# A change to a kernel

A Trainium2 kernel in raw Bass for eight cores. Each change is traced through the code before it is run; then its result is given, and at the end why.

## The inputs

From the reference program:

~~~python
kernel_name = 'mk_seq_postln_d1_jaxref_1024_da2124'
def setup_inputs(seed: int = 0):
    np.random.seed(seed)
    _w = jnp.asarray
    def _L0_attn_setup():
        import jax, jax.numpy as jnp
        import numpy as np
        B, T = (4, 2048)
        D_MODEL = 1024
        N_HEADS = 8
        HEAD_DIM = 256
        KV_LRANK = 64
        def _orthogonalize_per_head(w):
            chunks = w.reshape(N_HEADS, HEAD_DIM, D_MODEL)
            def ns(m):
                A = m @ m.T
                Bm = 1.5 * jnp.eye(HEAD_DIM, dtype=m.dtype) - 0.5 * A
                return Bm @ m
            return jax.vmap(ns)(chunks).reshape(w.shape)
        key = jax.random.key(seed)
        ks = jax.random.split(key, 6)
        def lin(k, out_dim, in_dim):
            bound = 1.0 / np.sqrt(in_dim)
            return jax.random.uniform(k, (out_dim, in_dim), jnp.float32, -bound, bound)
        Wq = _orthogonalize_per_head(lin(ks[0], N_HEADS * HEAD_DIM, D_MODEL))
        return {'x': jax.random.normal(ks[1], (B, T, D_MODEL), jnp.float32), 'Wq': Wq, 'Wkv_down': lin(ks[2], KV_LRANK, D_MODEL), 'Wk_up': lin(ks[3], N_HEADS * HEAD_DIM, KV_LRANK), 'Wv_up': lin(ks[4], N_HEADS * HEAD_DIM, KV_LRANK), 'Wo': lin(ks[5], D_MODEL, N_HEADS * HEAD_DIM)}
    _L0_attn_in = _L0_attn_setup()
    def _L0_ffn_setup():
        import jax, jax.numpy as jnp
        import numpy as np
        NUM_EXPERTS = 8
        EXPERT_CAPACITY = 2.0
        DIM = 1024
        HIDDEN_DIM = 4096
        key = jax.random.key(seed)
        k_x, k_g, k_w1, k_w2 = jax.random.split(key, 4)
        n, t, d, f, e = (8, 1024, DIM, HIDDEN_DIM, NUM_EXPERTS)
        x = jax.random.normal(k_x, (n, t, d), dtype=jnp.float32)
        gate_w = jax.random.normal(k_g, (e, d), dtype=jnp.float32) * 0.02
        w1 = jax.random.normal(k_w1, (e, d, f), dtype=jnp.float32) * 0.02
        w2 = jax.random.normal(k_w2, (e, f, d), dtype=jnp.float32) * 0.02
        return {'x': x, 'gate_w': gate_w, 'w1': w1, 'w2': w2}
    _L0_ffn_in = _L0_ffn_setup()
    _d = {
        "L0_attn_x": _L0_attn_in["x"],
        "L0_attn_Wq": _L0_attn_in["Wq"],
        "L0_attn_Wkv_down": _L0_attn_in["Wkv_down"],
        "L0_attn_Wk_up": _L0_attn_in["Wk_up"],
        "L0_attn_Wv_up": _L0_attn_in["Wv_up"],
        "L0_attn_Wo": _L0_attn_in["Wo"],
        "L0_ffn_gate_w": _L0_ffn_in["gate_w"],
        "L0_ffn_w1": _L0_ffn_in["w1"],
        "L0_ffn_w2": _L0_ffn_in["w2"],
    }
    _x0 = _d["L0_attn_x"]
    _d["L0_attn_x"] = jax.random.normal(jax.random.fold_in(jax.random.key(seed), 1), (16, 2048, 1024), dtype=_x0.dtype)
    del _x0
    return _d
~~~

## The kernel

This version passes the check below. Parts that the changes do not touch are left out, as marked.

~~~python
from contextlib import ExitStack
import numpy as np
import concourse.bass as bass
import concourse.mybir as mybir
from concourse.bass_utils import run_bass_kernel_spmd
from concourse.bass import IndirectOffsetOnAxis
F32 = mybir.dt.float32
BF16 = mybir.dt.bfloat16
U32 = mybir.dt.uint32
AF = mybir.ActivationFunctionType
ALU = mybir.AluOpType
AX = mybir.AxisListType
NB = 2
T = 2048
# ... lines 15 to 21 left out
NBE = NB * NE
RPB = 32
NR = NB * RPB
NIT = NE * NB
NRAD = 15
EPS = 1e-5
BASE = 16512
KB = 1024
NZ = NB * 16
DIG0 = 43
def head(r):
    return r % H
def block(r):
# ... lines 35 to 48 stand in the diff
    for m in range(1, NR // 2):
        if s == q_step(m):
            return ("q", m)
    for i in range(NZ_LOOP):
        if s == z_step(i):
            return ("z", i)
    if s == 8:
# ... lines 56 to 63 stand in the diff
        return ("wt", 2)
    if s == 9:
        return ("g", 0)
    if 18 <= s <= 21:
        return ("lt", s - 18)
# ... lines 69 to 85 left out
def number_slots():
    no, act, dve = {}, [], []
    for s in range(-LEAD, NR):
        for j in range(8):
            for key, job in ((("x", s, 1), first_job(s) if j == first_at(s) else None),
                             (("x", s, 2), second_job(s) if j == 5 else None),
                             (("max", s, j), ("max", j) if s + LEAD < NR else None)):
                if job is not None:
# ... lines 94 to 97 left out
SLOT, ACT_AT, DVE_AT = number_slots()
def build():
    nc = bass.Bass("TRN2", target_bir_lowering=False)
    st = ExitStack()
    x_d = nc.dram_tensor("x", [NB, T, D], F32, kind="ExternalInput").ap()
    xT_d = nc.dram_tensor("xT", [NB, D, T], F32, kind="ExternalInput").ap()
# ... lines 104 to 112 left out
    dig_d = nc.dram_tensor("dig", [128, NRAD, 3], U32, kind="ExternalInput").ap()
    out_d = nc.dram_tensor("out", [NB, T, D], F32, kind="ExternalOutput").ap()
    xg_d = [nc.dram_tensor(f"xg{b}", [T, D], BF16, kind="Internal").ap() for b in range(NB)]
    ffna_d = [nc.dram_tensor(f"ffna{b}", [T, D], F32, kind="Internal").ap() for b in range(NB)]
    def sem(name):
        return st.enter_context(nc.semaphore(name))
    s_pj, s_p1, s_tt, s_s, s_pv = sem("s_pj"), sem("s_p1"), sem("s_tt"), sem("s_s"), sem("s_pv")
    s_z, s_ct, s_px, s_ij, s_xt, s_h, s_y = (sem("s_z"), sem("s_ct"), sem("s_px"), sem("s_ij"), sem("s_xt"),
                                             sem("s_h"), sem("s_y"))
    s_own, s_init, s_pjv, s_lz, s_p1v = sem("s_own"), sem("s_init"), sem("s_pjv"), sem("s_lz"), sem("s_p1v")
    s_neg, s_tc, s_nrm, s_zs, s_zd = sem("s_neg"), sem("s_tc"), sem("s_nrm"), sem("s_zs"), sem("s_zd")
# ... lines 124 to 130 left out
    s_qz, s_x1, s_own_g, s_val, s_l2d = sem("s_qz"), sem("s_x1"), sem("s_own_g"), sem("s_val"), sem("s_l2d")
# ... lines 132 to 136 left out
    s_mr = [sem(f"s_mr{i}") for i in range(2)]
# ... lines 138 to 151 left out
    def at(name, shape, dtype, off):
        return nc.alloc_sbuf_tensor_at(name, shape, dtype, offset=off).ap()
    R1 = BASE
    R2 = R1 + 16 * KB
    R3 = R2 + 32 * KB
    R4 = R3 + 32 * KB
    R5 = R4 + 16 * KB
    R7 = R5 + 32 * KB
    R8 = R7 + 32 * KB
    R9 = R8 + 16 * KB
    RK = R9 + 16 * KB
    W1_AT = (R2, R2 + 16 * KB, R4, R1)
    w1_sb = [at(f"w1p{p}", [128, 8, 1024], BF16, W1_AT[p]) for p in range(4)]
    w2_sb = [at(f"w2h{dc}", [128, 32, 512], BF16, (R3, R7)[dc]) for dc in range(2)]
    hT_sb = at("hT", [128, 32, 512], BF16, R5)
    y_sb = at("y", [128, 4, D], F32, R8)
    xinT_sb = at("xinT", [128, 8, 512], BF16, R9)
    xn_sb = at("xn", [128, 4, D], BF16, R9 + 8 * KB)
    rows_sb = at("rows", [128, 4, D], F32, R9)
    l2_sb = [at(f"l2_{n}", [128, D], F32, W1_AT[n // 4] + n % 4 * 4 * KB) for n in range(16)]
    xT_sb = [at(f"xTs{b}", [128, 8, T], BF16, (R2, R3)[b]) for b in range(NB)]
# ... lines 173 to 179 stand in the diff
    E_sb = at("E", [128, 8, 512], BF16, R5 + 22 * KB)
    rS_sb = [at(f"rS{i}", [128, 512], F32, (R5 + 30 * KB, R8)[i]) for i in range(2)]
    oT_sb = at("oT", [128, 4, T], BF16, R7)
    zt_sb = at("zt", [128, 2, D], F32, R7 + 16 * KB)
    zx_sb = at("zx", [128, 2, D], F32, R5 + 22 * KB)
    woT_sb = at("woTs", [128, 8, 512], BF16, R7 + 16 * KB)
    xt_sb = at("xt", [128, 2, D], F32, R7 + 24 * KB)
    junk_sb = at("junk", [128, D], BF16, R8 + 2 * KB)
    wg_sb = at("wg", [128, 4, 1032], BF16, R8 + 4 * KB)
    A_sb = at("A", [128, 8, 512], BF16, R9)
    wv_sb = at("wvs", [128, 16, 128], BF16, R9 + 8 * KB)
    wkg_sb = at("wkg", [128, 8, 72], BF16, R9 + 12 * KB)
    off = [RK]
    def keep(name, shape, dtype, size):
        o = off[0]
        off[0] += (size + 31) // 32 * 32
        return at(name, shape, dtype, o)
    id_sb = keep("ids", [128, 128], BF16, 256)
    up_sb = keep("ups", [128, 128], BF16, 256)
    io_sb = keep("ios", [128, 128], BF16, 256)
    one_sb = keep("ones", [128, 128], BF16, 256)
    pt_sb = keep("pts", [128, 16, 2], F32, 128)
    dig_sb = keep("digs", [128, NRAD, 3], U32, 180)
    smk_sb = keep("smk", [128, NE, 16], F32, 512)
    lg_sb = keep("lg", [128, 32, NE], F32, 1024)
    P_sb = keep("P", [128, NBE, 16], F32, 1024)
    val_sb = keep("val", [128, NBE, 16, 5], BF16, 2560)
    lo_sb = keep("lo", [128, NBE, 16], BF16, 512)
    hi_sb = keep("hi", [128, NBE, 16], BF16, 512)
    ix_sb = keep("ix", [128, NBE, 4], U32, 256)
    g_sb = keep("g", [128, NBE, 4], F32, 256)
    B_sb = keep("B", [128, 16, 128], BF16, 4096)
    m4_sb = keep("m4", [128, 16, 4], BF16, 128)
    R_sb = keep("R", [128, 16, 4, 5], BF16, 640)
    ixf_sb = keep("ixf", [128, 4, 5], F32, 80)
    s1_sb = keep("s1", [128, 32, 2], F32, 256)
    ssq_sb = keep("ssq", [128, 32], F32, 128)
    mean_sb = keep("mean", [128, 32], F32, 128)
    rstd_sb = keep("rstd", [128, 32], F32, 128)
    nmr_sb = keep("nmr", [128, 32], F32, 128)
# ... lines 220 to 228 stand in the diff
    mh_sb = keep("mh", [128, 1], F32, 4)
    ixo_sb = keep("ixo", [128, 4], U32, 16)
    cand_sb, cmp_sb, bsel_sb, part_sb, gt_sb, eq_sb, inc_sb, exc_sb = [], [], [], [], [], [], [], []
    need_sb, pos_sb, tmp_sb, tm2_sb, pex_sb, gsel_sb, res_sb = [], [], [], [], [], [], []
    for b in range(NB):
        base = (R1, R9 + 8 * KB)[b]
# ... lines 235 to 249 left out
    ps_t = st.enter_context(nc.psum_tensor("ps", [128, 4096], F32))
    ps = [ps_t[:, q * 512:(q + 1) * 512] for q in range(8)]
    pw = [ps_t[:, 1024:2048], ps_t[:, 2048:3072]]
    psb = [ps[q].bitcast(BF16) for q in range(8)]
# ... lines 254 to 265 left out
    def column(it):
        return it % NB * NE + it // NB
    flat = "p a b -> p (a b)"
    with nc.Block() as blk:
        @blk.tensor
        def tensor_prog(t):
            def key_weights(bank, p):
                t.wait_ge(s_wq[p], 16)
                for c in range(8):
                    for h in range(2):
                        for k in range(2):
                            mm = t.matmul(bank[:, c * 128 + h * 64:c * 128 + (h + 1) * 64],
                                          wq_sb[:, p * 4 + h * 2 + k, c * 128:(c + 1) * 128],
                                          wk_sb[:, p * 4 + h * 2 + k, :], start=(k == 0), stop=(k == 1))
                return mm
            def queries(bank, m):
                p, qc, b = m % 4, m // 4 % 4, m // 16
                for k in range(8):
                    mm = t.matmul(bank, A_sb[:, k, p * 128:(p + 1) * 128], xT_sb[b][:, k, qc * 512:(qc + 1) * 512],
                                  start=(k == 0), stop=(k == 7))
                return mm
            def latents(u, k):
                t.wait_ge(s_xT0[u][k], 16)
                for i in range(2):
                    c0 = u * 1024 + i * 512
                    mm = t.matmul(ps[2 - 2 * u + i][0:72, :], wkg_sb[:, k, :], xT_sb[0][:, k, c0:c0 + 512],
                                  start=(k == 0), stop=(k == 7))
                if k == 7:
                    mm.then_inc(s_pj, 1)
                for tq in range(8):
                    tp = u * 8 + tq
                    mm = t.matmul(ps[4 + tp // 4][:, tp % 4 * 72:(tp % 4 + 1) * 72],
                                  xT_sb[0][:, k, tp * 128:(tp + 1) * 128], wkg_sb[:, k, :],
                                  start=(k == 0 and tp % 4 == 0), stop=(k == 7 and tp % 4 == 3))
                    if k == 7 and tp % 4 == 3:
                        mm.then_inc(s_pj, 1)
            t.wait_ge(s_sm, 2 * 16)
            key_weights(pw[0], 0).then_inc(s_pj, 1)
            t.wait_ge(s_init, 13)
# ... lines 305 to 307 left out
            t.wait_ge(s_pjv, 1)
            queries(ps[4], 0).then_inc(s_pj, 1)
            t.wait_ge(s_pja, 4)
            t.wait_ge(s_pjv, 3)
            t.wait_ge(s_lz, 1)
            t.wait_ge(s_qz, 1)
            def free_slot(n):
                if n >= 2:
                    t.wait_ge(s_p1v, DVE_AT[n - 2])
                    t.wait_ge(s_p1a, ACT_AT[n - 2])
            def emptied(n):
                t.wait_ge(s_p1v, DVE_AT[n])
                t.wait_ge(s_p1a, ACT_AT[n])
            def gate_product(bank, i):
                tp = i % 16
                for p in range(4):
                    mm = t.matmul(bank, oT_sb[:, p, tp * 128:(tp + 1) * 128], wg_sb[:, p, 1024:1032], start=(p == 0),
                                  stop=(p == 3))
                return mm
            def output_tile(bank, i):
                tp = i % 16
                for p in range(4):
                    lhs = oT_sb[:, p, tp * 128:(tp + 1) * 128]
                    t.matmul(bank[:, 0:512], lhs, wg_sb[:, p, 0:512], start=(p == 0), stop=(p == 3))
                    mm = t.matmul(bank[:, 512:1024], lhs, wg_sb[:, p, 512:1024], start=(p == 0), stop=(p == 3))
                return mm
            def side_job(s, which, job):
                n = SLOT[("x", s, which)]
                kind, i = job
                bank = pw[n % 2]
# ... lines 338 to 344 stand in the diff
                elif kind == "a":
                    mm = key_weights(bank, i)
                elif kind == "wo":
                    t.wait_ge(s_wo[i], 16)
                    t.wait_ge(s_wv, 16)
                    for dc in range(2):
                        for k in range(4):
                            mm = t.matmul(bank[:, dc * 512:(dc + 1) * 512], wv_sb[:, 4 * i + k, :],
                                          wo_sb[:, 4 * i + k, dc * 512:(dc + 1) * 512], start=(k == 0), stop=(k == 3))
                elif kind == "wt":
                    emptied(SLOT[("x", 7, 2)])
                    for p in (i, i + 1):
                        for c in range(8):
                            mm = t.transpose(psb[2 + n % 2 * 2 + p % 2][:, c * 128:(c + 1) * 128],
                                             wg_sb[:, p, c * 128:(c + 1) * 128], id_sb[:, :])
                elif kind == "g":
                    emptied(SLOT[("x", 8, 2)])
# ... lines 362 to 365 left out
                    for c in range(8):
                        mm = t.matmul(bank[:, 32:40], one_sb[:, :], wkg_sb[:, c, 64:72], start=(c == 0), stop=(c == 7))
                elif kind == "lt":
                    t.wait_ge(s_xT1, 8 * 16)
                    for k in range(8):
                        mm = t.matmul(bank[0:72, 0:512], wkg_sb[:, k, :], xT_sb[1][:, k, i * 512:(i + 1) * 512],
                                      start=(k == 0), stop=(k == 7))
                elif kind == "nt":
                    for tq in range(4):
                        tp = i * 4 + tq
                        for k in range(8):
                            mm = t.matmul(bank[:, tq * 72:(tq + 1) * 72], xT_sb[1][:, k, tp * 128:(tp + 1) * 128],
                                          wkg_sb[:, k, :], start=(k == 0), stop=(k == 7))
                else:
                    t.wait_ge(s_nrm, 8 * (i // 4 + 1))
                    if i == 0:
                        emptied(SLOT[("x", 9, 2)])
                    mm = output_tile(bank, i)
                mm.then_inc(s_p1, 1)
            def selection(b, i, bank):
                if i < NRAD:
                    t.wait_ge(s_par, b * NRAD + i + 1)
                    t.matmul(bank[:, 320:344], one_sb[:, :], part_sb[b][:, i % 2, :], start=True,
                             stop=True).then_inc(s_ct, 1)
                elif i == NRAD:
# ... lines 391 to 399 left out
                    t.matmul(bank[:, 384:512], one_sb[:, :], exc_sb[b][:, :], start=False,
                             stop=True).then_inc(s_ct, 1)
            def pv(n):
                g, kp = n // 16, n % 16
                h, b = head(g), batch(g)
# ... lines 405 to 411 stand in the diff
                        t.wait_ge(s_ix, 1)
                t.wait_ge(s_exp, n + 1)
                t.matmul(ps[6 + g % 2], lv_sb[b][:, kp, 64:192] if h % 2 == 0 else lv_sb[b][:, kp, 0:128],
                         E_sb[:, n % 8, :], start=(kp == 0), stop=(kp == 15)).then_inc(s_pv, 1)
            def slot_list(it, bank):
                t.wait_ge(s_bm, it + 1)
                t.wait_ge(s_ix, it)
                for tp in range(16):
                    mm = t.matmul(bank[:, 64:84], B_sb[:, tp, :], R_sb[:, tp, :, :].rearrange("p a v -> p (a v)"),
                                  start=(tp == 0), stop=(tp == 15))
                mm.then_inc(s_ij, 1)
            for s in range(-LEAD, NR):
                r2 = s + LEAD
                if r2 < NR and r2 >= 4:
                    emptied(SLOT[("x", q_step(r2 // 2), 1)])
                if r2 == RPB:
                    emptied(SLOT[("x", 25, 2)])
                    t.wait_ge(s_lz, 3)
                if s == 1 - LEAD:
                    t.wait_ge(s_pja, 6)
                    t.wait_ge(s_lz, 2)
                for kp in range(16):
                    if kp == 2 * first_at(s) and first_job(s) is not None:
# ... lines 435 to 459 stand in the diff
                            gate_product(side[:, 256:264], first_job(s)[1]).then_inc(s_z, 1)
# ... lines 461 to 479 stand in the diff
            pv(NR * 16 - 2)
            pv(NR * 16 - 1)
            def turn_rows(it, a):
                n = it * 4 + a
                t.wait_ge(s_gx[a], (it + 1) * 16)
                if n >= 2:
                    t.wait_ge(s_xe, n - 1)
                for c in range(8):
                    mm = t.transpose(psb[5 + n % 2][:, c * 128:(c + 1) * 128], xn_sb[:, a, c * 128:(c + 1) * 128],
                                     id_sb[:, :])
                mm.then_inc(s_xt, 1)
# ... lines 491 to 497 left out
            def between(p):
                if p < 8:
                    selection(1, 7 + p, ps[7])
                elif p == 8:
                    selection(1, NRAD, ps[7])
                elif p == 10:
                    t.wait_ge(s_cv, 2 * NRAD + 3)
                    selection(1, NRAD + 1, ps[7])
                elif p == 12:
                    t.wait_ge(s_cv, 2 * NRAD + 4)
                    slot_list(1, ps[7])
# ... lines 509 to 513 left out
            t.wait_ge(s_exp, NR * 16)
            t.wait_ge(s_p1v, DVE_AT[-1])
            t.wait_ge(s_p1a, ACT_AT[-1])
            t.wait_ge(s_nrm, NR - 1)
            for a in range(4):
                turn_rows(0, a)
            for it in range(NIT):
                e = it // NB
                t.wait_ge(s_xe, (it + 1) * 4)
                for j in range(32):
# ... lines 524 to 528 left out
                    for k in range(8):
                        mm = t.matmul(ps[n % 3], w1_sb[j // 8][:, k, (j % 8) * 128:(j % 8 + 1) * 128],
                                      xinT_sb[:, k, :], start=(k == 0), stop=(k == 7))
                    mm.then_inc(s_h, 1)
                    if it == 0 and j in (1, 4, 7, 10):
                        if j == 1:
                            t.wait_ge(s_nrm, NR)
# ... lines 536 to 538 left out
                    if it == 1 and j == 4:
                        slot_list(2, ps[7])
                    if it > 0 and j == 16 and it + 2 < NIT:
                        slot_list(it + 2, ps[7])
                t.wait_ge(s_zs, NZ - NZ_LOOP)
                for i in range(8):
# ... lines 545 to 552 left out
                    for fc in range(32):
# ... lines 554 to 557 left out
                        mm = t.matmul(ps[3 + n % 2], hT_sb[:, fc, sp * 128:(sp + 1) * 128], w2_sb[dc][:, fc, :],
                                      start=(fc == 0), stop=(fc == 31))
                    mm.then_inc(s_y, 1)
# ... lines 561 to 565 left out
        def vector_prog(v):
            n_own = [0]
            def own(inst):
                n_own[0] += 1
                inst.then_inc(s_own, 1)
                v.wait_ge(s_own, n_own[0])
            v.memset(one_sb[:, :], 1.0).then_inc(s_init, 1)
# ... lines 573 to 582 stand in the diff
            v.memset(smk_sb[:, :, 0:1], 0.0).then_inc(s_init, 1)
            def natural(bank, b, i):
                nat = bank[:, 0:288].rearrange("p (a m) -> p a m", a=4)
                v.tensor_copy(lv_sb[b][:, i * 4:(i + 1) * 4, 64:128], nat[:, :, 0:64])
                return v.tensor_copy(lg_sb[:, b * 16 + i * 4:b * 16 + (i + 1) * 4, :], nat[:, :, 64:72])
            for i in range(2):
# ... lines 589 to 597 stand in the diff
                v.tensor_tensor(out=oT_sb[half(h), h // 2, qc * 512:(qc + 1) * 512], in0=ps[6 + g % 2][half(h), :],
                                in1=rS_sb[g % 2][half(h), :], op=ALU.mult).then_inc(s_nrm, 1)
            def residual(i, banks):
                u = i % 2
                v.wait_ge(s_xl[u], (i // 2 + 1) * 16)
# ... lines 603 to 613 left out
            def moments(i):
                own(v.tensor_scalar(out=mean_sb[:, i:i + 1], in0=s1_sb[:, i, 0:1], scalar1=s1_sb[:, i, 1:2],
                                    scalar2=-1.0 / D, op0=ALU.add, op1=ALU.mult))
                v.wait_ge(s_sq, i + 1)
                v.scalar_tensor_tensor(out=var_sb[:, i:i + 1], in0=mean_sb[:, i:i + 1], scalar=mean_sb[:, i:i + 1],
                                       in1=ssq_sb[:, i:i + 1], op0=ALU.mult, op1=ALU.subtract).then_inc(s_var, 1)
            def gate_shift(b):
                lg = lg_sb[:, b * 16:(b + 1) * 16, :]
                full = [128, 16, NE]
                own(v.tensor_tensor(out=pex_sb[b][:, :, :],
                                    in0=mean_sb[:, b * 16:(b + 1) * 16].unsqueeze(2).to_broadcast(full),
                                    in1=sg_sb[:, :].unsqueeze(1).to_broadcast(full), op=ALU.mult))
                own(v.tensor_tensor(out=lg, in0=lg, in1=pex_sb[b][:, :, :], op=ALU.add))
            def gate_norm(b):
                lg = lg_sb[:, b * 16:(b + 1) * 16, :]
                full = [128, 16, NE]
                v.wait_ge(s_rd, (b + 1) * 16)
                own(v.tensor_tensor(out=lg, in0=lg, in1=rstd_sb[:, b * 16:(b + 1) * 16].unsqueeze(2).to_broadcast(full),
                                    op=ALU.mult))
                own(v.reduce_max(sm_sb[:, 0, :], lg, axis=AX.X))
                v.tensor_tensor(out=lg, in0=lg, in1=sm_sb[:, 0, :].unsqueeze(2).to_broadcast(full),
                                op=ALU.subtract).then_inc(s_lg, 1)
            def gate_scale(b):
                v.wait_ge(s_gex, b + 1)
                own(v.reduce_sum(sm_sb[:, 0, :], pex_sb[b][:, :, :], axis=AX.X))
# ... lines 639 to 644 left out
            def digit_try(b, i):
                wide = [128, NE, 3, 16]
                own(v.tensor_tensor(out=cand_sb[b][:, :, :],
                                    in0=bsel_sb[b][:, i % 2, :, 0:1].bitcast(U32).to_broadcast([128, NE, 3]),
                                    in1=dig_sb[:, i, :].unsqueeze(1).to_broadcast([128, NE, 3]), op=ALU.bitwise_or))
                own(v.tensor_tensor(out=cmp_sb[b][:, :, :, :],
                                    in0=P_sb[:, b * NE:(b + 1) * NE, :].unsqueeze(2).to_broadcast(wide),
                                    in1=cand_sb[b][:, :, :].bitcast(F32).unsqueeze(3).to_broadcast(wide),
                                    op=ALU.is_ge))
                with nc.allow_low_precision(reason="counts up to 16 are exact"):
                    v.reduce_sum(part_sb[b][:, i % 2, :], cmp_sb[b][:, :, :, :], axis=AX.X).then_inc(s_par, 1)
            def digit_take(b, i, bank):
                v.wait_ge(s_ct, b * (NRAD + 2) + i + 1)
# ... lines 658 to 661 left out
                v.wait_ge(s_cv, b * (NRAD + 2) + i + 1)
                own(v.reduce_max(bsel_sb[b][:, (i + 1) % 2, :, 0:1], bsel_sb[b][:, i % 2, :, :], axis=AX.X))
# ... lines 664 to 668 left out
            def ties(b):
                P = P_sb[:, b * NE:(b + 1) * NE, :]
                thr = bsel_sb[b][:, NRAD % 2, :, 0:1].to_broadcast([128, NE, 16])
                own(v.tensor_tensor(out=gt_sb[b][:, :, :], in0=P, in1=thr, op=ALU.is_gt))
                with nc.allow_low_precision(reason="counts up to 16 are exact"):
                    v.reduce_sum(part_sb[b][:, 1, 0:NE], gt_sb[b][:, :, :], axis=AX.X).then_inc(s_eq, 1)
                own(v.tensor_tensor(out=eq_sb[b][:, :, :], in0=P, in1=thr, op=ALU.is_equal))
                earlier(b, eq_sb[b][:, :, :], s_eq)
            def chosen(b, bank):
                gsel = gsel_sb[b][:, :, :]
                v.wait_ge(s_ct, b * (NRAD + 2) + NRAD + 1)
# ... lines 680 to 684 left out
                v.wait_ge(s_cv, b * (NRAD + 2) + NRAD + 1)
# ... lines 686 to 688 left out
            def positions(b, bank):
                v.wait_ge(s_ct, (b + 1) * (NRAD + 2))
                v.tensor_copy(pos_sb[b][:, :], bank[:, 384:512]).then_inc(s_cv, 1)
            def places(b):
                pos, tmp, tm2 = pos_sb[b][:, :], tmp_sb[b][:, :], tm2_sb[b][:, :]
                v.wait_ge(s_cv, (b + 1) * (NRAD + 2))
# ... lines 695 to 703 left out
            def slot_masks(it):
                c = column(it)
                v.wait_ge(s_val, it % NB + 1)
# ... lines 707 to 722 left out
                                       op0=ALU.mult, op1=ALU.add).then_inc(s_ix, 1)
            def side_job(s, which, job):
                n = SLOT[("x", s, which)]
                kind, i = job
                bank = pw[n % 2]
# ... lines 728 to 734 stand in the diff
                    v.tensor_copy(woT_sb[:, :, (i + 1) * 128:(i + 2) * 128],
                                  psb[3 + n % 2 * 2].rearrange("p (c q) -> p c q", c=8)).then_inc(s_p1v, 1)
                elif kind == "g":
                    v.tensor_copy(sg_sb[:, :], bank[:, 32:40])
                    v.tensor_copy(wg_sb[:, :, 1024:1032],
                                  bank[:, 0:32].rearrange("p (a e) -> p a e", a=4)).then_inc(s_p1v, 1)
                elif kind == "nt":
                    natural(bank, 1, i).then_inc(s_p1v, 1)
                elif kind == "z":
# ... lines 744 to 765 stand in the diff
                        side_job(s, 2, second_job(s))
# ... lines 767 to 787 stand in the diff
                            digit_take(0, s - DIG0, ps[side])
                        if s == DIG0 + NRAD:
# ... lines 790 to 800 stand in the diff
                if s == DIG0 + NRAD + 1:
                    places(0)
                if s == DIG0 + NRAD + 2:
                    slot_masks(0)
                if s == DIG0 + NRAD + 3:
                    slot_values(0, ps[6 + (s + 1) % 2])
            def take_rows(it, a):
                n = it * 4 + a
                v.wait_ge(s_xt, n + 1)
                v.tensor_copy(xinT_sb[:, :, a * 128:(a + 1) * 128],
                              psb[5 + n % 2].rearrange("p (c q) -> p c q", c=8)).then_inc(s_xe, 1)
            for a in range(4):
                take_rows(0, a)
            normalise(NR - 1)
            for i in range(NZ_LOOP, NZ):
# ... lines 816 to 820 left out
                moments(i)
            gate_shift(1)
            gate_norm(1)
            gate_scale(1)
            digit_try(1, 0)
            for i in range(7):
                digit_take(1, i, ps[7])
                digit_try(1, i + 1)
            def between(p):
                if p < 8:
                    digit_take(1, 7 + p, ps[7])
                    if p < 7:
                        digit_try(1, 8 + p)
                    else:
                        ties(1)
# ... lines 836 to 867 left out
            for it in range(NIT):
# ... lines 869 to 879 left out
                if it == NIT - 1:
                    v.tensor_scalar(out=ixo_sb[:, :], in0=ix_sb[:, c, :], scalar1=float(T), scalar2=None,
# ... lines 882 to 888 left out
                for i in range(8):
# ... lines 890 to 903 left out
                    if it == NIT - 1:
                        row = rows_sb[:, sp, dc * 512:(dc + 1) * 512]
                        v.scalar_tensor_tensor(out=row, in0=ps[3 + i % 2], scalar=g_sb[:, c, sp:sp + 1], in1=row,
# ... lines 907 to 918 left out
        def scalar_prog(c):
            n_own = [0]
            def own(inst):
                n_own[0] += 1
                inst.then_inc(s_own_a, 1)
                c.wait_ge(s_own_a, n_own[0])
            c.preload_act_table_set("natural_log_exp_and_others")
            c.wait_ge(s_pj, 1)
            c.copy(A_sb[:, :, 0:128], pw[0].rearrange("p (c q) -> p c q", c=8)).then_inc(s_pja, 1)
            c.wait_ge(s_init, 13)
            c.wait_ge(s_pj, 2)
            for i in range(2):
                c.copy(latS[0][0:64, i * 512:(i + 1) * 512], ps[2 + i][0:64, :]).then_inc(s_pja, 1)
            c.wait_ge(s_pj, 5)
            c.copy(q_sb[0:64, 0, :], ps[4][0:64, :]).then_inc(s_pja, 1)
            c.wait_ge(s_pj, 6)
            for i in range(2):
                c.copy(latS[0][0:64, (2 + i) * 512:(3 + i) * 512], ps[i][0:64, :]).then_inc(s_pja, 1)
# ... lines 937 to 942 left out
            def inv_sum(g):
                h = head(g)
                c.wait_ge(s_ln, g + 1)
                c.activation(out=rS_sb[g % 2][half(h), :], in_=rS_sb[g % 2][half(h), :], func=AF.Exp,
                             scale=-1.0).then_inc(s_rs, 1)
            def side_job(s, which, job):
                n = SLOT[("x", s, which)]
                kind, i = job
                bank = pw[n % 2]
                if kind in BY_ACT:
                    c.wait_ge(s_p1, n + 1)
                if kind == "q":
                    c.copy(q_sb[0:64, 2 * i % 8, :], bank[0:64, 0:512]).then_inc(s_p1a, 1)
# ... lines 956 to 960 left out
                elif kind == "wt":
                    c.copy(woT_sb[:, :, i * 128:(i + 1) * 128],
                           psb[2 + n % 2 * 2].rearrange("p (c q) -> p c q", c=8)).then_inc(s_p1a, 1)
                elif kind == "lt":
                    c.copy(latS[1][0:64, i * 512:(i + 1) * 512], bank[0:64, 0:512]).then_inc(s_p1a, 1)
# ... lines 966 to 980 left out
                    s_gex, 1)
            for s in range(-LEAD, NR):
                now = first_job(s)
                before = first_job(s - 1)
                for kp in range(16):
# ... lines 986 to 1004 stand in the diff
                    if s >= 0:
                        c.wait_ge(s_s, n + 1)
                        if n >= 8:
                            c.wait_ge(s_pv, n - 7)
                        c.activation(out=E_sb[:, n % 8, :], in_=ps[n % 2], func=AF.Exp,
                                     scale=1.0 / 16.0).then_inc(s_exp, 1)
            log_sum(NR - 1)
            inv_sum(NR - 1)
# ... lines 1013 to 1050 left out
        def gpsimd_prog(g):
            n_own = [0]
            def own(inst):
                n_own[0] += 1
                inst.then_inc(s_own_g, 1)
                g.wait_ge(s_own_g, n_own[0])
            def load_wq(p):
                g.dma_start(out=wq_sb[:, 4 * p:4 * p + 4, :],
                            in_=wq_d[p * 512:(p + 1) * 512, :].rearrange("(c p) f -> p c f", p=128)).then_inc(
                                s_wq[p], 16)
            g.dma_start(out=wkg_sb[:, :, :], in_=wkg_d[:, :, :]).then_inc(s_sm, 16)
            g.dma_start(out=wk_sb[:, :, :], in_=wk_d[:, :, :]).then_inc(s_sm, 16)
            load_wq(0)
# ... lines 1064 to 1070 stand in the diff
            load_wq(1)
            g.dma_start(out=id_sb[:, :], in_=cst_d[:, 0:128]).then_inc(s_cst, 16)
            g.dma_start(out=up_sb[:, :], in_=cst_d[:, 128:256]).then_inc(s_cst, 16)
            g.dma_start(out=io_sb[:, :], in_=cst_d[:, 256:384]).then_inc(s_cst, 16)
# ... lines 1075 to 1081 stand in the diff
                                s_wo[p], 16)
            g.wait_ge(s_p1, SLOT[("x", 7, 2)] + 1)
            for c in range(8):
                g.dma_start(out=xT_sb[1][:, c, :], in_=xT_d[1, c * 128:(c + 1) * 128, :]).then_inc(s_xT1, 16)
            def load_w1(e, p):
# ... lines 1087 to 1093 left out
            def gather(it):
                b, e = it % NB, it // NB
# ... lines 1096 to 1130 left out
            for i in range(NZ):
                if i == NZ_LOOP - 1:
# ... lines 1133 to 1135 left out
                    g.wait_ge(s_cv, NRAD + 2)
# ... lines 1137 to 1143 left out
                if 8 <= i < 16:
                    g.wait_ge(s_p1, SLOT[("x", q_step(15), 1)] + 1)
# ... lines 1146 to 1153 left out
                if 24 <= i < 28:
                    g.wait_ge(s_p1, SLOT[("x", q_step(31), 1)] + 1)
# ... lines 1156 to 1163 left out
            for it in range(NIT):
                b, e = it % NB, it // NB
                if it + 1 < NIT:
                    gather(it + 1)
                if b == NB - 1 and e + 1 < NE:
# ... lines 1169 to 1186 left out
                if b == NB - 1 and e + 1 < NE:
# ... lines 1188 to 1208 left out
        def sync_prog(y):
            y.dma_start(out=pt_sb[:, :, :], in_=pt_d[:, :, :]).then_inc(s_tab, 16)
            y.dma_start(out=dig_sb[:, :, :], in_=dig_d[:, :, :]).then_inc(s_tab, 16)
            def load_x(i):
                if i >= 2:
                    if i - 2 < NZ_LOOP:
                        y.wait_ge(s_p1v, DVE_AT[SLOT[("x", z_step(i - 2), 1)]])
# ... lines 1216 to 1219 left out
            def store_x1(i):
                y.wait_ge(s_x1, i + 1)
                y.dma_start(out=ffna_d[i // 16][i % 16 * 128:(i % 16 + 1) * 128, :], in_=ztile(i)).then_inc(
                    s_x1f[i % 2], 16)
            for s in range(-2, NR):
# ... lines 1225 to 1235 stand in the diff
                for i in range(NZ_LOOP):
                    if s == z_step(i) + 1:
                        store_x1(i)
            load_x(NZ_LOOP + 2)
            load_x(NZ_LOOP + 3)
# ... lines 1241 to 1286 left out
def kernel(L0_attn_x, L0_attn_Wq, L0_attn_Wkv_down, L0_attn_Wk_up, L0_attn_Wv_up,
# ... lines 1288 to 1291 left out
    wkg = np.concatenate([np.asarray(L0_attn_Wkv_down).T, np.asarray(L0_ffn_gate_w).T], axis=1)
# ... lines 1293 to 1298 left out
    woT = np.ascontiguousarray(np.asarray(L0_attn_Wo).T)
# ... lines 1300 to 1302 left out
    cst = np.concatenate([np.eye(128), k[:, None] < k[None, :], np.broadcast_to(k[None, :], (128, 128))],
                         axis=1).astype(np.float32)
    pt = np.stack([np.broadcast_to(k[:, None], (128, 16)), np.broadcast_to(np.arange(16)[None, :], (128, 16))],
                  axis=2).astype(np.float32)
    digits = [[d << (2 * (NRAD - 1 - i)) for d in (1, 2, 3)] for i in range(NRAD)]
    dig = np.ascontiguousarray(np.broadcast_to(np.array(digits, np.uint32)[None], (128, NRAD, 3)))
# ... lines 1309 to 1317 left out
    out = np.concatenate([r["out"] for r in res.results], axis=0)
    return out.reshape(16, T, D).astype(np.float32)
~~~

## The check

Each version is built for the chip and then run in the instruction-level simulator with its race detector on. The run must end, and the outputs must be finite and agree with the reference within bounds. A version can fail by a data race, a semaphore race, a deadlock, NaN or inf, wrong values, a read of memory that it has not written, or a refusal by the build. The simulator fills memory that was never written with NaN and refuses most reads of bytes that still belong to an earlier tile.

## Change 1, to the kernel above

~~~diff
--- before.py
+++ after.py
@@ -35,14 +35,14 @@
     return r % RPB // H
 def batch(r):
     return r // RPB
-LEAD = 3
+LEAD = 4
 NZ_LOOP = 28
 def max_item(s, j):
-    return (j // 4, j % 4, s + LEAD) if s < 2 - LEAD else (s + LEAD, j // 2, j % 2)
+    return (j // 2, (s + LEAD) * 2 + j % 2) if s < 2 - LEAD else ((s + LEAD) % 2 * 2 + j // 4, j % 4)
 def first_at(s):
-    return 0 if s == -1 else 2
+    return 0 if s == -2 else 3
 def q_step(m):
-    return m - 2 if m < 3 else 2 * m - 5
+    return m - 3 if m < 3 else 2 * m - 5
 def z_step(i):
     return 10 + 2 * i if i < 25 else 35 + i
 def first_job(s):
@@ -56,8 +56,8 @@
         return ("wt", 0)
     return None
 def second_job(s):
-    if -2 <= s <= 0:
-        return ("a", s + 3)
+    if -3 <= s <= -1:
+        return ("a", s + 4)
     if 4 <= s <= 7:
         return ("wo", s - 4)
     if s == 8:
@@ -173,7 +173,7 @@
     wq_sb = at("wqs", [128, 16, D], BF16, R3)
     wo_sb = at("wos", [128, 16, D], BF16, R3)
     latS = [at(f"latS{b}", [128, T], BF16, (R4, R5 + 8 * KB)[b]) for b in range(NB)]
-    latZ = [at(f"latZ{b}", [128, T], BF16, (R4, R5 + 8 * KB)[b] + 4 * KB) for b in range(NB)]
+    latR = [at(f"latR{b}", [128, T], BF16, (R4, R5 + 8 * KB)[b] + 4 * KB) for b in range(NB)]
     lv_sb = [at(f"lv{b}", [128, 16, 192], BF16, (R4, R5 + 8 * KB)[b] + 8 * KB) for b in range(NB)]
     wk_sb = at("wks", [128, 16, LR], BF16, R4 + 14 * KB)
     q_sb = at("qs", [128, 8, 512], BF16, R5)
@@ -220,9 +220,9 @@
     var_sb = keep("var", [128, 32], F32, 128)
     sg_sb = keep("sg", [128, NE], F32, 32)
     sm_sb = keep("sm", [128, 2, 16], F32, 128)
-    mx_sb = keep("mx", [128, 2, 4, 2], F32, 64)
-    neg_sb = keep("neg", [128, 2, 128], BF16, 512)
-    tT_sb = keep("tT", [128, 2, 128], BF16, 512)
+    mx_sb = keep("mx", [128, 2, 2, 4, 4], F32, 256)
+    neg_sb = keep("neg", [128, 128], BF16, 256)
+    tT_sb = keep("tT", [128, 128], BF16, 256)
     bn_sb = keep("bn", [128, 4, 2, 6], F32, 192)
     mv_sb = keep("mv", [128, 4, 8], F32, 128)
     eps_sb = keep("eps", [128, 1], F32, 4)
@@ -338,7 +338,7 @@
                 free_slot(n)
                 if kind == "q":
                     if i < 4:
-                        emptied(SLOT[("x", i - 3, 2)])
+                        emptied(SLOT[("x", i - 4, 2)])
                     if i == 16:
                         t.wait_ge(s_xT1, 8 * 16)
                     mm = queries(bank[:, 0:512], i)
@@ -405,7 +405,7 @@
                 if kp == 0:
                     if g >= 2:
                         t.wait_ge(s_nrm, g - 1)
-                    t.wait_ge(s_tc, min(g + 2, NR))
+                    t.wait_ge(s_tc, min((g + 1) // 2 + 1, NR // 2))
                     t.wait_ge(s_zd, tiles_upto(g - 1))
                     t.wait_ge(s_cv, min(max(g - DIG0, 0), NRAD + 2))
                     if g == DIG0 + NRAD + 4:
@@ -435,25 +435,27 @@
                         side_job(s, 1, first_job(s))
                     if kp == 10 and second_job(s) is not None:
                         side_job(s, 2, second_job(s))
-                    if s == -1 and kp == 0:
-                        emptied(SLOT[("x", -1, 1)])
+                    if s == -2 and kp == 0:
+                        emptied(SLOT[("x", s, 1)])
                     if r2 < NR:
-                        r, j, kh = max_item(s, kp // 2)
-                        hb = kp % 2
-                        k0 = kh * 1024 + hb * 512
+                        ra = r2 // 2 * 2
+                        j, kc = max_item(s, kp // 2)
                         n = SLOT[("max", s, kp // 2)]
-                        if hb == 0:
+                        if kp % 2 == 0:
                             free_slot(n)
-                        mm = t.matmul(pw[n % 2][:, hb * 512:(hb + 1) * 512], q_sb[:, r % 8, j * 128:(j + 1) * 128],
-                                      latZ[batch(r)][:, k0:k0 + 512], start=True, stop=True)
-                        if hb == 1:
-                            mm.then_inc(s_p1, 1)
+                            t.matmul(pw[n % 2][:, 0:512], q_sb[0:64, ra % 8, j * 128:(j + 1) * 128],
+                                     latS[batch(r2)][0:64, kc * 512:(kc + 1) * 512], start=True, stop=True)
+                            t.matmul(pw[n % 2][:, 512:1024], q_sb[64:128, (ra + 1) % 8, j * 128:(j + 1) * 128],
+                                     latR[batch(r2)][64:128, kc * 512:(kc + 1) * 512], start=True,
+                                     stop=True).then_inc(s_p1, 1)
                             if s == -LEAD:
                                 latents(1, kp // 2)
                     if kp == 9:
                         side = ps[6 + (s + 1) % 2]
                         if s >= 1:
                             t.wait_ge(s_nrm, s)
+                        if s == DIG0 + NRAD + 3:
+                            slot_list(0, side)
                         if DIG0 <= s < DIG0 + NRAD + 2:
                             selection(0, s - DIG0, side)
                         if first_job(s) is not None and first_job(s)[0] == "z":
@@ -461,19 +463,17 @@
                         if s == -2:
                             t.wait_ge(s_pjv, 5)
                             t.wait_ge(s_cst, 3 * 16)
-                        if s == DIG0 + NRAD + 3:
-                            slot_list(0, side)
-                        if s >= -2 and s + 2 < NR:
-                            t.wait_ge(s_neg, s + 3)
-                            t.transpose(psb[6 + (s + 1) % 2][:, 0:128], neg_sb[:, s % 2, :],
-                                        id_sb[:, :]).then_inc(s_tt, 1)
+                        if s % 2 == 0 and -2 <= s < NR - 2:
+                            t.wait_ge(s_neg, (s + 2) // 2 + 1)
+                            t.transpose(psb[6 + (s + 1) % 2][:, 0:128], neg_sb[:, :], id_sb[:, :]).then_inc(s_tt, 1)
                     if s >= 0:
                         n = s * 16 + kp
                         if kp == 0:
                             t.wait_ge(s_mr[s % 2], (s // 2 + 1) * 64)
                         if n >= 2:
                             t.wait_ge(s_exp, n - 1)
-                        t.matmul(ps[n % 2], latS[batch(s)][:, kp * 128:(kp + 1) * 128], q_sb[:, s % 8, :], start=True,
+                        lat = latS[batch(s)] if s % 2 == 0 else latR[batch(s)]
+                        t.matmul(ps[n % 2], lat[:, kp * 128:(kp + 1) * 128], q_sb[:, s % 8, :], start=True,
                                  stop=True).then_inc(s_s, 1)
                         if n >= 2:
                             pv(n - 2)
@@ -573,10 +573,11 @@
             for b in range(NB):
                 own(v.memset(latS[b][64:128, :], 0.0))
                 v.memset(latS[b][64:65, :], 1.0).then_inc(s_init, 1)
-                v.memset(latZ[b][64:128, :], 0.0).then_inc(s_init, 1)
+                own(v.memset(latR[b][0:64, :], 0.0))
+                v.memset(latR[b][0:1, :], 1.0).then_inc(s_init, 1)
                 v.memset(lv_sb[b][:, :, 0:64], 1.0).then_inc(s_init, 1)
                 v.memset(lv_sb[b][:, :, 128:192], 1.0).then_inc(s_init, 1)
-            v.memset(neg_sb[:, :, :], 0.0).then_inc(s_init, 1)
+            v.memset(neg_sb[:, :], 0.0).then_inc(s_init, 1)
             v.memset(mh_sb[:, :], -0.5).then_inc(s_init, 1)
             v.memset(eps_sb[:, :], EPS).then_inc(s_init, 1)
             own(v.memset(smk_sb[:, :, :], 1.0))
@@ -589,9 +590,9 @@
                 v.wait_ge(s_pj, 3 + i)
                 natural(ps[4 + i], 0, i).then_inc(s_pjv, 1)
             v.wait_ge(s_pja, 3)
-            v.tensor_copy(latZ[0][0:64, 0:1024], latS[0][0:64, 0:1024]).then_inc(s_lz, 1)
+            v.tensor_copy(latR[0][64:128, 0:1024], latS[0][0:64, 0:1024]).then_inc(s_lz, 1)
             v.wait_ge(s_pj, 5)
-            v.tensor_copy(q_sb[0:64, 1, :], ps[4][64:128, :]).then_inc(s_pjv, 1)
+            v.tensor_copy(q_sb[64:128, 1, :], ps[4][64:128, :]).then_inc(s_pjv, 1)
             def normalise(g):
                 h, qc = head(g), block(g)
                 v.wait_ge(s_rs, g + 1)
@@ -728,7 +729,7 @@
                 if kind in BY_DVE:
                     v.wait_ge(s_p1, n + 1)
                 if kind == "q":
-                    v.tensor_copy(q_sb[0:64, (2 * i + 1) % 8, :], bank[64:128, 0:512]).then_inc(s_p1v, 1)
+                    v.tensor_copy(q_sb[64:128, (2 * i + 1) % 8, :], bank[64:128, 0:512]).then_inc(s_p1v, 1)
                 elif kind == "wo":
                     v.tensor_copy(wg_sb[:, i, 512:1024], bank[:, 512:1024]).then_inc(s_p1v, 1)
                 elif kind == "wt":
@@ -744,22 +745,26 @@
                     residual(i, bank).then_inc(s_p1v, 1)
             for s in range(-LEAD, NR):
                 r2 = s + LEAD
+                before = first_job(s - 1)
                 if s == 1 - LEAD:
                     v.wait_ge(s_pja, 6)
-                    v.tensor_copy(latZ[0][0:64, 1024:2048], latS[0][0:64, 1024:2048]).then_inc(s_lz, 1)
+                    v.tensor_copy(latR[0][64:128, 1024:2048], latS[0][0:64, 1024:2048]).then_inc(s_lz, 1)
                 for j in range(8):
                     if s == 1 - LEAD and j == 1:
                         for i in range(2, 4):
                             v.wait_ge(s_pj, 5 + i)
                             natural(ps[4 + i], 0, i).then_inc(s_pjv, 1)
-                    if j == 2 and s == DIG0 - 2:
-                        gate_shift(0)
-                    if j == 2 and s == DIG0 - 1:
-                        gate_norm(0)
-                    if j == 2 and DIG0 <= s < DIG0 + NRAD:
-                        digit_try(0, s - DIG0)
-                    if j == 2 and s == DIG0 + NRAD:
-                        ties(0)
+                    if j == 3:
+                        if DIG0 <= s < DIG0 + NRAD:
+                            digit_try(0, s - DIG0)
+                        if s == DIG0 + NRAD:
+                            ties(0)
+                        if before is not None and before[0] == "z":
+                            moments(before[1])
+                        if s == DIG0 - 2:
+                            gate_shift(0)
+                        if s == DIG0 - 1:
+                            gate_norm(0)
                     if j == first_at(s) and first_job(s) is not None:
                         side_job(s, 1, first_job(s))
                     if j == 5 and second_job(s) is not None:
@@ -767,21 +772,19 @@
                     if r2 < NR:
                         n = SLOT[("max", s, j)]
                         v.wait_ge(s_p1, n + 1)
-                        r, q, kh = max_item(s, j)
-                        v.reduce_max(mx_sb[:, r % 2, q, kh:kh + 1], pw[n % 2], axis=AX.X).then_inc(s_p1v, 1)
-                        if kh == 1 and q == 3:
-                            v.wait_ge(s_p1v, DVE_AT[n])
-                            v.reduce_max(neg_sb[:, r % 2, 0:4], mx_sb[:, r % 2, :, :], axis=AX.X,
-                                         negate=True).then_inc(s_neg, 1)
+                        q, kc = max_item(s, j)
+                        v.reduce_max(mx_sb[:, r2 // 2 % 2, :, q, kc],
+                                     pw[n % 2].rearrange("p (h k) -> p h k", h=2), axis=AX.X).then_inc(s_p1v, 1)
                     if j == 2 and s >= 1:
                         normalise(s - 1)
                     if j == 4:
                         side = 6 + (s + 1) % 2
-                        if s >= -2 and s + 2 < NR:
-                            v.wait_ge(s_tt, s + 3)
-                            if s >= 0:
-                                v.wait_ge(s_mr[s % 2], (s + 2) // 2 * 64)
-                            v.tensor_copy(tT_sb[0:4, s % 2, :], psb[side][0:4, 0:128]).then_inc(s_tc, 1)
+                        if s % 2 == 0 and -2 <= s < NR - 2:
+                            m = (s + 2) // 2
+                            v.wait_ge(s_tt, m + 1)
+                            for h in range(2):
+                                v.wait_ge(s_mr[h], m * 64)
+                            v.tensor_copy(tT_sb[0:8, :], psb[side][0:8, 0:128]).then_inc(s_tc, 1)
                         if first_job(s) is not None and first_job(s)[0] == "z":
                             logits(first_job(s)[1], ps[side][:, 256:264])
                         if DIG0 <= s < DIG0 + NRAD:
@@ -790,11 +793,13 @@
                             chosen(0, ps[side])
                         if s == DIG0 + NRAD + 1:
                             positions(0, ps[side])
-                if first_job(s) is not None and first_job(s)[0] == "z":
-                    moments(first_job(s)[1])
+                if r2 < NR and r2 % 2 == 1:
+                    v.wait_ge(s_p1v, DVE_AT[SLOT[("max", s, 7)]])
+                    v.reduce_max(neg_sb[:, 0:8], mx_sb[:, r2 // 2 % 2, :, :, :].rearrange("p h q k -> p (h q) k"),
+                                 axis=AX.X, negate=True).then_inc(s_neg, 1)
                 if s == 22:
                     v.wait_ge(s_p1a, ACT_AT[SLOT[("x", 21, 2)]])
-                    v.tensor_copy(latZ[1][0:64, :], latS[1][0:64, :]).then_inc(s_lz, 1)
+                    v.tensor_copy(latR[1][64:128, :], latS[1][0:64, :]).then_inc(s_lz, 1)
                 if s == DIG0 - 1:
                     gate_scale(0)
                     v.wait_ge(s_tab, 2 * 16)
@@ -986,19 +991,19 @@
                     n = s * 16 + kp
                     if kp == 2 and s >= 1:
                         log_sum(s - 1)
+                    if kp == 4 and s >= 1:
+                        inv_sum(s - 1)
                     if kp == 2 * first_at(s) and now is not None:
                         side_job(s, 1, now)
-                    if kp == 4 and s >= 1:
-                        inv_sum(s - 1)
                     if kp == 10 and second_job(s) is not None:
                         side_job(s, 2, second_job(s))
-                    if now is not None and now[0] == "z" and kp == 8:
+                    if now is not None and now[0] == "z" and kp == 10:
                         c.wait_ge(s_p1v, DVE_AT[SLOT[("x", s, 1)]])
                         squares(now[1])
                     if before is not None and before[0] == "z":
-                        if kp == 6:
+                        if kp == 8:
                             scale_log(before[1], 1)
-                        if kp == 7:
+                        if kp == 9:
                             scale_exp(before[1], 1)
                     if s == DIG0 - 1 and kp == 9:
                         gate_exp(0)
@@ -1064,7 +1069,9 @@
             for c in range(8):
                 g.dma_start(out=xT_sb[0][:, c, 0:1024], in_=xT_d[0, c * 128:(c + 1) * 128, 0:1024]).then_inc(
                     s_xT0[0][c], 16)
-            g.memset(q_sb[64:128, :, :], 0.0).then_inc(s_qz, 1)
+            for r in range(8):
+                z = g.memset(q_sb[64:128, r, :] if r % 2 == 0 else q_sb[0:64, r, :], 0.0)
+            z.then_inc(s_qz, 1)
             for c in range(8):
                 g.dma_start(out=xT_sb[0][:, c, 1024:2048], in_=xT_d[0, c * 128:(c + 1) * 128, 1024:2048]).then_inc(
                     s_xT0[1][c], 16)
@@ -1075,7 +1082,7 @@
             load_wq(2)
             load_wq(3)
             g.dma_start(out=wv_sb[:, :, :], in_=wvp_d[:, :, :]).then_inc(s_wv, 16)
-            g.wait_ge(s_p1, SLOT[("x", 0, 2)] + 1)
+            g.wait_ge(s_p1, SLOT[("x", -1, 2)] + 1)
             for p in range(4):
                 g.dma_start(out=wo_sb[:, 4 * p:4 * p + 4, :],
                             in_=woT_d[p * 512:(p + 1) * 512, :].rearrange("(c p) f -> p c f", p=128)).then_inc(
@@ -1225,11 +1232,13 @@
                 for i in range(NZ_LOOP):
                     if s == z_step(i) + 1:
                         load_x(i + 2)
-                if s + 2 < NR:
-                    y.wait_ge(s_tc, s + 3)
-                    for j in range(4):
-                        y.dma_start(out=q_sb[64:65, (s + 2) % 8, j * 128:(j + 1) * 128],
-                                    in_=tT_sb[j:j + 1, s % 2, :]).then_inc(s_mr[s % 2], 16)
+                if s % 2 == 0 and -2 <= s < NR - 2:
+                    y.wait_ge(s_tc, (s + 2) // 2 + 1)
+                    for h in range(2):
+                        row = 64 if h == 0 else 0
+                        for j in range(4):
+                            y.dma_start(out=q_sb[row:row + 1, (s + 2 + h) % 8, j * 128:(j + 1) * 128],
+                                        in_=tT_sb[4 * h + j:4 * h + j + 1, :]).then_inc(s_mr[h], 16)
                 if s == 4:
                     load_x(0)
                     load_x(1)
~~~

### Trace

1. The diff, hunk by hunk.
 - Schedule: LEAD 3→4, a new `max_item`, `first_at` (0 at s=-2, else 3), `q_step`; "a" jobs move to s=-3..-1.
 - Buffers: latZ becomes latR. mx is [128,2,2,4,4]. neg and tT lose their ring of two.
 - TensorE: `emptied(x, i-4, 2)`; s_tc threshold per pair; max matmuls use K=64 halves; slot_list moves earlier at kp 9; transposes on even s only; odd rows score against latR.
 - VectorE: init memsets of latR; copies into latR[64:128]; odd queries to q[64:128]; moments moved to j=3 of the next step; max, neg and tT once per pair.
 - ScalarE: inv_sum, squares, scale_log and scale_exp move.
 - GpSimd: eight alternating q memsets; the wo load waits on x,-1,2.
 - Sync: bias rows go to row 64 or row 0, on s_mr[h].

2. Init count. Signalled memsets: one_sb 1; per batch latS, latR, lv, lv = 4, so 8; neg, mh, eps 3; smk 1. The total is 13, as `wait_ge(s_init, 13)` wants. The latR zero fill is `own`ed before row 0 is set to 1. Row space: mx grows by 192 B, neg and tT shrink by 256 B each, so the total falls.

3. Are all bytes of latR and q written before use? latR[0:64] comes from memsets. latR[0][64:128] comes from two copies: columns 0:1024 (s_lz 1, waited before the loop) and 1024:2048 (s_lz 2, waited at s=-3). latR[1] is copied at s=22 after the "lt" copies, and s_lz 3 is waited at r2=32. Even q slots: rows 0:64 data by ScalarE, 64:128 zero. Odd slots: rows 64:128 data by VectorE, 0:64 zero. The Pool writes are disjoint from the data writes. Only the eighth memset signals. The Trainium skill gives GpSimd as strict FIFO per Q7 core, with completion requiring all eight cores, idle ones included, so that signal follows each core's earlier shares.

4. Algebra. Even rows: latS row 64 = 1 meets the bias in q row 64. Odd rows: latR row 0 = 1 meets the bias in q row 0. `row = 64 if h == 0 else 0` agrees. The neg columns are (h q), so tT row 4h+j is half h, query tile j, matching the DMA source.

5. Max coverage. s=-4: q=0..3, kc=0,1. s=-3: q=0..3, kc=2,3. That suits the two halves of the first latents. From s=-2, even r2 gives q=0,1 and odd r2 gives q=2,3, all kc. Every [q,kc] pair of both h is written once per pair. The reduce reads [128,2,512] and writes [128,2]. The neg reduce runs when r2 is odd, after waiting for DVE_AT of max 7. mx alternates by pair.

6. Can the K=64 matmuls collide? They are row tiles 0 and 64. The skill's PSUM page warns against different row tiles in one bank; here they write pw columns 0:512 and 512:1024, two banks. One increment on the second suffices because matmuls complete in program order. free_slot guards reuse.

7. Query timing. Pair m is needed for maxima at s=2m-4. q_step: m=1 at -2 (j 0, before the maxima, with `emptied(x,-2,1)`), m=2 at -1, m=3 at 1, m=31 at 57. For r2=4 the wait is q_step(2)=-1. Weights: m=1 waits x,-3,2, which is "a" p=1; m=3 waits x,-1,2. The wo load over wq waits for the last "a" at s=-1. Slot reuse: pair m overwrites pair m-4, last scored at s=2m-7, while the overwrite follows a PE job of step 2m-5. It closes.

8. The single neg and tT. Pair m: neg at the end of s=2m-3, transpose at s=2m-2 kp 9 awaiting s_neg m+1, tT at j=4 awaiting s_tt m+1. The next neg is at the end of s=2m-1, after that s_tt wait, so the write-after-read is ordered. tT awaits s_mr[0] and s_mr[1] ≥ 64m; m=0 waits 0, m=31 waits 1984, with all earlier DMAs issued. Each s_mr[h] gains 4·16=64 per pair, and a new pair cannot be issued before the old one finished, so no count is ambiguous. Score s waits (s//2+1)·64: 64 at s=0,1, 2048 at s=63. Transposes run s=-2..60, 32 of them, as do the negs.

9. Banks 6/7. Even s transposes go to psb[7]; ps[7] held g=s-1, and s_nrm ≥ s is awaited. At s=-2, s_pjv 5 covers the natural latents. pv for g=1 needs tT of step 0: s_tc 2, and (1+1)//2+1=2. g=63 is capped at 32. For even g the prior step has no transpose. Digit steps: at odd s only selection writes the bank; at even s VectorE first waits s_tt, issued after selection and gate product. At s=61 slot_list precedes the gate product, so logits, waiting for s_z, do not read while slot_list writes. pv(62) waits s_ix 1.

10. moments at j=3 of the next step: is s1 ordered after residual, now that the end-of-step s_p1v wait is gone on even s? z at 10: `squares(0)` on ScalarE waits DVE_AT of residual at kp 10; at s=11, VectorE's normalise(10) at j=2 waits s_rs from inv_sum, later on ScalarE. So moments follows it. i=27: residual at 62, moments at 63 after normalise(62). gate_shift at 41 comes after moments(15) in the same j block.

11. Deadlock. ScalarE scale_log at kp 8 needs moments at j=3, which needs max slots through j=2 (PE kp 4), inv_sum (kp 4) and the previous step's squares. TensorE kp 9 needs digit_try at j=3. Sync's store_x1 at z+1 precedes the next even step's bias, needed two steps later. No cycle appears. The producer of s_x1 is on lines left out.

12. Weighing. The riskiest new access is the reuse of one neg and tT buffer per pair, with bias rows written into q; it closes by `v.wait_ge(s_tt, m + 1)` and `v.wait_ge(s_mr[h], m * 64)`. Next is the lost s_p1v wait, covered through s_rs. No fault was found; the forecast is that the version passes, the remaining doubt being in the left-out lines.

Verdict before the run: it passes the check (chance of passing: 86 in 100).

### Result

The version passed the check. It also gave the right result on a Trainium2 chip.

## Why change 1 passed

A near version failed with a data race:

~~~text
PsumBankConflict: PSUM bank conflict (core 0): DVE READ(ps) and the earlier PE WRITE(ps) both use PSUM bank 6, partitions 0-31, and nothing orders them: the earlier instruction is PE instruction #4192 and engine DVE is only synchronized with PE instructions through #4176.
Prior Instruction I-8122 :  PE Matmult out=[dt.float32@ps_set+3136:[[4096, 128], [1, 20]]] in=[dt.bfloat16@R_111_set+300:[[320, 128], [1, 20]], dt.bfloat16@B_109_set+1920:[[2048, 128], [1, 128]]] start_tensor_calc=False stop_tensor_calc=True tile_size=(128, 128) tile_position=(0, 0)  update:S[s_ij]++1
[cut]
~~~

From that version to this one:

~~~diff
--- before.py
+++ after.py
@@ -455,4 +455,6 @@
                         if s >= 1:
                             t.wait_ge(s_nrm, s)
+                        if s == DIG0 + NRAD + 3:
+                            slot_list(0, side)
                         if DIG0 <= s < DIG0 + NRAD + 2:
                             selection(0, s - DIG0, side)
@@ -465,6 +467,4 @@
                             t.wait_ge(s_neg, (s + 2) // 2 + 1)
                             t.transpose(psb[6 + (s + 1) % 2][:, 0:128], neg_sb[:, :], id_sb[:, :]).then_inc(s_tt, 1)
-                        if s == DIG0 + NRAD + 3:
-                            slot_list(0, side)
                     if s >= 0:
                         n = s * 16 + kp
~~~

At s = `DIG0 + NRAD + 3` = 61 the side bank is `ps[6 + (s + 1) % 2]` = ps[6]. TensorE writes it twice at kp 9: `slot_list(0, side)` into columns 64:84, and `gate_product(side[:, 256:264], ...)`, since `z_step(26)` = 61. VectorE's `logits(first_job(s)[1], ps[side][:, 256:264])` at j == 4 is fed by the gate product's `s_z`.

In this version `slot_list` is issued before the gate product. The PSUM page of the Trainium skill says matmuls start and complete in program order, so the gate product's increment also covers the slot-list matmuls.

In the near version `slot_list` stood after it. The message shows that order failing: a DVE read of bank 6 against a PE matmul that writes 20 columns from ps+3136, which is column 64 of bank 6, and increments `s_ij`, with DVE synchronized only through an earlier PE instruction. The message does not print the read. DVE's synchronization stops at #4176, 16 PE instructions before #4192, and `slot_list` issues 16 matmuls, so it ends at the gate product: the place of `logits`. The columns are disjoint, but the skill page's rule is bank by quadrant, not address.

The move is needed because s = 61 is odd: the transpose and its `v.wait_ge(s_tt, m + 1)` now run on even s only. Before the change a transpose queued behind `slot_list` at s = 61, and VectorE awaited it ahead of `logits`.

The trace in hindsight. The forecast was right. Step 9 decided it: it named s=61, the issue order and `s_z`, though it did not say that the per-step `s_tt` wait had protected the old order.

Step 10 is true: it rests the ordering of `moments` on `normalise` awaiting `s_rs`, whose increment by `inv_sum` follows the earlier `squares` wait on ScalarE. It shows this for z at 10 and for i=27 at 62, and the same order holds at every other z step of the loop.

Step 12 ranks "the reuse of one neg and tT buffer per pair" as riskiest and leaves out the order of the two writes to bank 6 at s=61, where the near version broke.

Step 11 left the producer of `s_x1` open, and the bodies of `logits` and `residual` are left out too; the pass settles both for this version.

To carry over. When a per-step instruction whose semaphore wait also covered earlier matmuls is thinned to every other step, check on the dropped steps that each read of that PSUM bank by another engine still waits for the last TensorE write to it, whatever columns it uses.
